# Pool setup ordering, separated loop waits, and PSUM placement of the score maxima and their transpose in a fused attention, FFN and expert kernel

A Trainium2 kernel in raw Bass, reviewed for correctness before it was run.

## The reference

~~~python
import numpy as np
import jax
import jax.numpy as jnp
def _softmax(x, axis=-1):
    return jax.nn.softmax(x, axis=axis)
def _gelu(x):
    return jax.nn.gelu(x, approximate=True)
def _silu(x):
    return jax.nn.silu(x)
def _sigmoid(x):
    return jax.nn.sigmoid(x)
def _layernorm(x, axis=-1, eps=1e-05):
    m = jnp.mean(x, axis=axis, keepdims=True)
    v = jnp.var(x, axis=axis, keepdims=True)
    return (x - m) / jnp.sqrt(v + eps)
def _scatter_add(tgt, idx, src, axis=0):
    return tgt.at[idx].add(src)
def _segment_sum(src, seg, n):
    return jax.ops.segment_sum(src, seg, n)
kernel_name = 'mk_prb_d1_jaxref_r4_564115'
def setup_inputs(seed: int=0):
    np.random.seed(seed)
    _w = jnp.asarray
    def _L0_attn_setup():
        import jax, jax.numpy as jnp
        import numpy as np
        B, S, D, H, W, FFN = (2, 1024, 256, 16, 64, 1024)
        HD = D // H
        def layer_norm(x, g, b):
            mu = x.mean(-1, keepdims=True)
            var = ((x - mu) ** 2).mean(-1, keepdims=True)
            return (x - mu) * jax.lax.rsqrt(var + 1e-05) * g + b
        def sliding_window_attn(x, Wq, bq, Wk, bk, Wv, bv, Wo, bo):
            b, s, d = x.shape
            nb = s // W
            q = (x @ Wq + bq).reshape(b, nb, W, H, HD)
            k = (x @ Wk + bk).reshape(b, nb, W, H, HD)
            v = (x @ Wv + bv).reshape(b, nb, W, H, HD)
            pad = [(0, 0), (1, 1), (0, 0), (0, 0), (0, 0)]
            kp, vp = (jnp.pad(k, pad), jnp.pad(v, pad))
            kc = jnp.concatenate([kp[:, :-2], kp[:, 1:-1], kp[:, 2:]], axis=2)
            vc = jnp.concatenate([vp[:, :-2], vp[:, 1:-1], vp[:, 2:]], axis=2)
            scale = jnp.asarray(1.0 / np.sqrt(HD), x.dtype)
            scores = jnp.einsum('bnqhd,bnkhd->bhnqk', q, kc) * scale
            i = jnp.arange(W)[:, None]
            j = jnp.arange(3 * W)[None, :]
            band = jnp.abs(i + W - j) <= W
            kidx = jnp.arange(nb)[:, None] * W - W + jnp.arange(3 * W)[None, :]
            valid = (kidx >= 0) & (kidx < s)
            mask = band[None, :, :] & valid[:, None, :]
            scores = jnp.where(mask[None, None], scores, jnp.asarray(-1000000000.0, x.dtype))
            attn = jax.nn.softmax(scores, axis=-1)
            out = jnp.einsum('bhnqk,bnkhd->bnqhd', attn, vc).reshape(b, s, d)
            return out @ Wo + bo
        key = jax.random.key(seed)
        ks = jax.random.split(key, 16)
        s = 1.0 / np.sqrt(D)
        inp = {'x': jax.random.normal(ks[0], (B, S, D), jnp.float32), 'Wq': jax.random.normal(ks[1], (D, D), jnp.float32) * s, 'bq': jnp.zeros((D,), jnp.float32), 'Wk': jax.random.normal(ks[2], (D, D), jnp.float32) * s, 'bk': jnp.zeros((D,), jnp.float32), 'Wv': jax.random.normal(ks[3], (D, D), jnp.float32) * s, 'bv': jnp.zeros((D,), jnp.float32), 'Wo': jax.random.normal(ks[4], (D, D), jnp.float32) * s, 'bo': jnp.zeros((D,), jnp.float32), 'g1': jnp.ones((D,), jnp.float32), 'b1': jnp.zeros((D,), jnp.float32), 'W1': jax.random.normal(ks[5], (D, FFN), jnp.float32) * s, 'c1': jnp.zeros((FFN,), jnp.float32), 'W2': jax.random.normal(ks[6], (FFN, D), jnp.float32) * (1.0 / np.sqrt(FFN)), 'c2': jnp.zeros((D,), jnp.float32), 'g2': jnp.ones((D,), jnp.float32), 'b2': jnp.zeros((D,), jnp.float32)}
        return inp
    _L0_attn_in = _L0_attn_setup()
    def _L0_ffn_setup():
        import jax, jax.numpy as jnp
        import numpy as np
        B, S, H, E = (2, 2048, 256, 8)
        SCALE = 0.5
        key = jax.random.key(seed)
        k1, k2 = jax.random.split(key)
        x = jax.random.normal(k1, (B, S, H), dtype=jnp.float32)
        gate_w = jax.random.normal(k2, (E, H), dtype=jnp.float32) * 0.02
        coeff = SCALE * (1.0 + 0.05 * jnp.arange(E, dtype=jnp.float32))
        expert_w = coeff[:, None, None] * jnp.eye(H, dtype=jnp.float32)
        return {'x': x, 'gate_w': gate_w, 'expert_w': expert_w}
    _L0_ffn_in = _L0_ffn_setup()
    _d = {'L0_attn_x': _L0_attn_in['x'], 'L0_attn_Wq': _L0_attn_in['Wq'], 'L0_attn_bq': _L0_attn_in['bq'], 'L0_attn_Wk': _L0_attn_in['Wk'], 'L0_attn_bk': _L0_attn_in['bk'], 'L0_attn_Wv': _L0_attn_in['Wv'], 'L0_attn_bv': _L0_attn_in['bv'], 'L0_attn_Wo': _L0_attn_in['Wo'], 'L0_attn_bo': _L0_attn_in['bo'], 'L0_attn_g1': _L0_attn_in['g1'], 'L0_attn_b1': _L0_attn_in['b1'], 'L0_attn_W1': _L0_attn_in['W1'], 'L0_attn_c1': _L0_attn_in['c1'], 'L0_attn_W2': _L0_attn_in['W2'], 'L0_attn_c2': _L0_attn_in['c2'], 'L0_attn_g2': _L0_attn_in['g2'], 'L0_attn_b2': _L0_attn_in['b2'], 'L0_ffn_gate_w': _L0_ffn_in['gate_w'], 'L0_ffn_expert_w': _L0_ffn_in['expert_w']}
    _x0 = _d['L0_attn_x']
    _d['L0_attn_x'] = jax.random.normal(jax.random.fold_in(jax.random.key(seed), 1), (8, 1024, 256), dtype=_x0.dtype)
    del _x0
    return _d
def reference(L0_attn_x, L0_attn_Wq, L0_attn_bq, L0_attn_Wk, L0_attn_bk, L0_attn_Wv, L0_attn_bv, L0_attn_Wo, L0_attn_bo, L0_attn_g1, L0_attn_b1, L0_attn_W1, L0_attn_c1, L0_attn_W2, L0_attn_c2, L0_attn_g2, L0_attn_b2, L0_ffn_gate_w, L0_ffn_expert_w):
    def _L0_attn_ref(x, Wq, bq, Wk, bk, Wv, bv, Wo, bo, g1, b1, W1, c1, W2, c2, g2, b2):
        import jax, jax.numpy as jnp
        import numpy as np
        B, S, D, H, W, FFN = (2, 1024, 256, 16, 64, 1024)
        HD = D // H
        def layer_norm(x, g, b):
            mu = x.mean(-1, keepdims=True)
            var = ((x - mu) ** 2).mean(-1, keepdims=True)
            return (x - mu) * jax.lax.rsqrt(var + 1e-05) * g + b
        def sliding_window_attn(x, Wq, bq, Wk, bk, Wv, bv, Wo, bo):
            b, s, d = x.shape
            nb = s // W
            q = (x @ Wq + bq).reshape(b, nb, W, H, HD)
            k = (x @ Wk + bk).reshape(b, nb, W, H, HD)
            v = (x @ Wv + bv).reshape(b, nb, W, H, HD)
            pad = [(0, 0), (1, 1), (0, 0), (0, 0), (0, 0)]
            kp, vp = (jnp.pad(k, pad), jnp.pad(v, pad))
            kc = jnp.concatenate([kp[:, :-2], kp[:, 1:-1], kp[:, 2:]], axis=2)
            vc = jnp.concatenate([vp[:, :-2], vp[:, 1:-1], vp[:, 2:]], axis=2)
            scale = jnp.asarray(1.0 / np.sqrt(HD), x.dtype)
            scores = jnp.einsum('bnqhd,bnkhd->bhnqk', q, kc) * scale
            i = jnp.arange(W)[:, None]
            j = jnp.arange(3 * W)[None, :]
            band = jnp.abs(i + W - j) <= W
            kidx = jnp.arange(nb)[:, None] * W - W + jnp.arange(3 * W)[None, :]
            valid = (kidx >= 0) & (kidx < s)
            mask = band[None, :, :] & valid[:, None, :]
            scores = jnp.where(mask[None, None], scores, jnp.asarray(-1000000000.0, x.dtype))
            attn = jax.nn.softmax(scores, axis=-1)
            out = jnp.einsum('bhnqk,bnkhd->bnqhd', attn, vc).reshape(b, s, d)
            return out @ Wo + bo
        a = sliding_window_attn(x, Wq, bq, Wk, bk, Wv, bv, Wo, bo)
        h = layer_norm(a + x, g1, b1)
        f = jax.nn.gelu(h @ W1 + c1) @ W2 + c2
        return layer_norm(f + h, g2, b2)
    def _L0_ffn_ref(x, gate_w, expert_w):
        import jax, jax.numpy as jnp
        import numpy as np
        B, S, H, E = (2, 2048, 256, 8)
        SCALE = 0.5
        scores = jnp.einsum('bsh,eh->bse', x, gate_w)
        chosen = jnp.argmax(scores, axis=-1)
        onehot = jax.nn.one_hot(chosen, gate_w.shape[0], dtype=x.dtype)
        expert_out = jnp.einsum('bsh,efh->bsef', x, expert_w)
        return x + jnp.einsum('bsef,bse->bsf', expert_out, onehot)
    x = L0_attn_x
    xn = _layernorm(x, axis=-1)
    x = x + _L0_attn_ref(xn, L0_attn_Wq, L0_attn_bq, L0_attn_Wk, L0_attn_bk, L0_attn_Wv, L0_attn_bv, L0_attn_Wo, L0_attn_bo, L0_attn_g1, L0_attn_b1, L0_attn_W1, L0_attn_c1, L0_attn_W2, L0_attn_c2, L0_attn_g2, L0_attn_b2) + _L0_ffn_ref(xn, L0_ffn_gate_w, L0_ffn_expert_w)
    return x
_drawn_inputs = setup_inputs
def setup_inputs(seed=0):
    import zlib
    import numpy as np
    out = dict(_drawn_inputs(seed))
    spreads = {'L0_attn_bq': (0.0, 0.8),
     'L0_attn_bk': (0.0, 2.0),
     'L0_attn_bv': (0.0, 0.294),
     'L0_attn_bo': (0.0, 0.284),
     'L0_attn_g1': (1.0, 0.2),
     'L0_attn_b1': (0.0, 0.294),
     'L0_attn_c1': (0.0, 0.524),
     'L0_attn_c2': (0.0, 0.369),
     'L0_attn_g2': (1.0, 0.2),
     'L0_attn_b2': (0.0, 0.1)}
    factors = {'L0_ffn_gate_w': 11.107}
    for name, (base, spread) in spreads.items():
        noise = np.random.default_rng([zlib.crc32(name.encode()), seed]).standard_normal(out[name].shape)
        drawn = base * np.exp(spread * noise) if base else spread * noise
        out[name] = jnp.asarray(drawn.astype(out[name].dtype))
    for name, factor in factors.items():
        out[name] = (out[name] * factor).astype(out[name].dtype)
    return out
~~~

## The kernel before

This version failed with a data race:

~~~text
RaceCondition: Serialization hazard (Pool instruction with Q7 core 2 reading SBUF partitions 32-47 then Pool instruction with Q7 core 0 reading SBUF partitions 32-47): the earlier instruction is Pool instruction #15 and engine Pool is only synchronized with Pool instructions through #14 when the current instruction issues; two Q7 cores both reading, or both writing, the same 16 SBUF partitions at the same time can corrupt data and hang the Pool engine (seen on trn2 hardware). Make the Pool engine wait for the earlier instruction's completion before it issues the current one.
Earlier instruction:
I-418 :  PL TensorScalarAffineSelect out=[dt.float32@ident_set:[[128, 128], [1, 128]]] in=[R[Pool_val_1065353216_419], dt.float32@ident_set:[[128, 128], [1, 128]]] base=0 pattern=[[-1, 128]] channel_multiplier=1 compare_op=AluOpType.not_equal fill_value=nan  update:S[pprep]++1
Current instruction:
I-422 :  PL TensorScalarAffineSelect out=[dt.float16@k_s_set+294912:[[9216, 32], [1, 9216]]] in=[R[Pool_val_1132462080_423], dt.float16@k_s_set+294912:[[9216, 32], [1, 9216]]] base=-16 pattern=[[0, 8], [0, 1152]] channel_multiplier=1 compare_op=AluOpType.not_equal fill_value=nan  update:S[pprep]++1
~~~

Parts that the change does not touch are left out, as marked.

~~~python
from contextlib import ExitStack
import concourse.bass as bass
from concourse import mybir
from concourse.alu_op_type import AluOpType as ALU
ACT = mybir.ActivationFunctionType
F32 = mybir.dt.float32
F16 = mybir.dt.float16
BF16 = mybir.dt.bfloat16
AX = mybir.AxisListType
P = 128
W = 64
HD = 16
WS = 16.0
KONE = 256.0
NEG = -1.0e30
EPS = 1e-5
LEAD = 12
LAG = 2
class Count:
    def __init__(self, sem, per, credit=0):
        self.sem, self.per, self.credit = sem, per, credit
    def wait(self, eng, b, k):
        k = max(k, 0)
        if isinstance(b, int) and b * self.per + k <= 0:
            return
        eng.wait_ge(self.sem, b * self.per + (k + self.credit))
def build(nc, x, Wq, bq_c, Wk, bk_c, Wv, bv, Wo, bo, g1_c, b1, W1, c1_c, W2, c2, g2, b2, gateT, expT, b1_c, out):
    NB, S, D = x.shape
    F = W1.shape[1]
    E = gateT.shape[1]
    H = D // HD
    T = S // P
    DC = D // P
    FC = F // P
    HALF = S // 2
    TH = T // 2
    G = H // 4
    STEPS = G * T
    WIN = 3 * W
    QW = 4 * W
    EXP_SCALE = HD ** -0.5 / (WS * WS)
    VW = 32
    x_v = x.rearrange("b (t p) d -> b p t d", p=P)
    out_v = out.rearrange("b (t p) d -> b p t d", p=P)
    res_dram = nc.dram_tensor("res_dram", (NB, P, T, D), F32, kind="Internal").ap()
    max_dram = nc.dram_tensor("max_dram", (G, 4, S), F16, kind="Internal").ap()
    with ExitStack() as ctx:
        def sb(name, shape, dt):
            return ctx.enter_context(nc.sbuf_tensor(name, shape, dt))
        def count(name, per, credit=0):
            return Count(ctx.enter_context(nc.semaphore(name)), per, credit)
        ident = sb("ident", [P, P], F32)
        mask = sb("mask", [P, 3, WIN], BF16)
        ones16 = sb("ones16", [P, P], F16)
        wqk_h, wqk_l = sb("wqk_h", [P, DC, 2 * D], F16), sb("wqk_l", [P, DC, 2 * D], F16)
# ... lines 56 to 64 left out
        c1c = sb("c1c", [P, FC], F32)
        bc = sb("bc", [P, 4, D], F32)
        iota8 = sb("iota8", [P, E], F32)
        neghalf = sb("neghalf", [P, T], F32)
        x_sb = sb("x_sb", [P, T, D], F32)
        xn = sb("xn", [P, T, D], F32)
        xnbo = sb("xnbo", [P, T, D], F32)
        res_r = sb("res_r", [P, T, D], F32)
        tr_h, tr_l = sb("tr_h", [P, DC, S], F16), sb("tr_l", [P, DC, S], F16)
        pool1 = sb("pool1", [P, 2, 4, S], F16)
        pool0 = sb("pool0", [P, 2, 8, HALF], F16)
        pool2 = sb("pool2", [P, 3 * 4 * QW], F32)
        q_s = sb("q_s", [P, H, S + 2 * W], F16)
        k_s = sb("k_s", [P, H // 2, S + 2 * W], F16)
        v_a = sb("v_a", [P, T, H, VW], F32)
        m_sb = sb("m_sb", [P, H, T], F32)
        mT = sb("mT", [4 * T, G, P], F16)
        junk = sb("junk", [P, WIN], BF16)
        sc = sb("sc", [P, T, E], F32)
        oh = sb("oh", [P, T, E], F32)
        oh2 = sb("oh2", [P, T, E], F32)
        mx8 = sb("mx8", [P, 2, T], F32)
        rec = sb("rec", [P, T, H], F32)
        st = sb("st", [P, 3, T, 6], F32)
        mv = sb("mv", [P, 3, T, 2], F32)
        ve = sb("ve", [P, 3, T], F32)
        rs = sb("rs", [P, 3, T], F32)
        nm = sb("nm", [P, 2, T], F32)
        ftmp = sb("ftmp", [P, 2, D], F32)
        qk_h, qk_l = pool1[:, 0], pool1[:, 1]
        gH = [pool0[:, 0], pool1[:, 0].rearrange("p a (c t) -> p (a c) t", c=2)]
        gL = [pool0[:, 1], pool1[:, 1].rearrange("p a (c t) -> p (a c) t", c=2)]
        oT = pool0[:, :, :, :].rearrange("p a c t -> p (a c t)").bitcast(F32).rearrange("p (g t) -> p g t", g=G)
        prob = pool2[:, :].rearrange("p (s h q) -> p s h q", s=3, h=4)
        n1 = pool2[:, 0:T * D].rearrange("p (t d) -> p t d", t=T)
# ... lines 100 to 104 left out
        bank = [ctx.enter_context(nc.psum_tensor(f"bank{i}", [P, 512], F32)) for i in range(8)]
        SB, TB, OB, MB = bank[0:2], bank[2:4], bank[4:6], bank[6:8]
        w_in = count("w_in", 0)
        prep = count("prep", 0)
        pprep = count("pprep", 0)
        prep_mm = count("prep_mm", 0)
        x_in = count("x_in", 16)
        bn0, ag0, ve0, rs0, nm0 = (count(n, k) for n, k in (("bn0", T), ("ag0", T), ("ve0", 1), ("rs0", 1), ("nm0", 1)))
        xn_rdy = count("xn_rdy", T)
        xT_ps, xT_h, xT_l = count("xT_ps", 4), count("xT_h", 4), count("xT_l", 4)
        qk_ps, qk_hi, qk_lo = count("qk_ps", 8), count("qk_hi", 8), count("qk_lo", 8)
        v_ps, v_ev = count("v_ps", T), count("v_ev", 2 * T)
        onehot = count("onehot", 6)
        res_p = count("res_p", 3)
        ex_ps, ex_ev = count("ex_ps", T * E // 2), count("ex_ev", T * E)
        NSTACK = 98
        stack = count("stack", 16 * NSTACK)
        res_st, res_in, out_st = count("res_st", 16), count("res_in", 16), count("out_st", 16)
        S_ps, mx = count("S_ps", 2 * STEPS), count("mx", 2 * STEPS)
        mT_ps, mT_ev, mrow = count("mT_ps", G), count("mT_ev", G), count("mrow", 32 * G)
        mx_st = count("mx_st", 16 * G)
        ST_ps, ex_done, masked, pv = (count(n, k) for n, k in (("ST_ps", 2 * STEPS), ("exp_done", 2 * STEPS), ("masked", 2 * STEPS), ("pv", STEPS)))
        oT_ev = count("oT_ev", 2 * G)
        t1_ps, rc, att, t2_ps, aT_ev, wo_ps = (count(n, T) for n in ("t1_ps", "rc", "att", "t2_ps", "aT_ev", "wo_ps"))
        r1, bn1, ag1, ve1, rs1, nm1, n1_rdy = (count(n, k) for n, k in (("r1", T), ("bn1", T), ("ag1", T), ("ve1", 1), ("rs1", 1), ("nm1", 1), ("n1_rdy", T)))
        nT_ps, nT_h, nT_l = count("nT_ps", 4), count("nT_h", 4), count("nT_l", 4)
        u_ps, gel, g_hi, g_lo = (count(n, 2 * FC) for n in ("u_ps", "gel", "g_hi", "g_lo"))
        f_ps, bn2, ag2, ve2, rs2, f1 = (count(n, T) for n in ("f_ps", "bn2", "ag2", "ve2", "rs2", "f1"))
        f2 = count("f2", T)
        block = ctx.enter_context(nc.Block())
        def wcols(k, w):
            return stage[:, k:k + w]
        SQK = wcols(0, 2 * DC * D).rearrange("p (w c d) -> p w c d", w=2, c=DC)
        SVG = wcols(1024, DC * (D + E)).rearrange("p (c d) -> p c d", c=DC)
        SW1 = x_sb[:, :, :].rearrange("p t d -> p (t d)").rearrange("p (c f) -> p c f", c=DC)
        SW2 = xn[:, :, :].rearrange("p t d -> p (t d)").rearrange("p (c d) -> p c d", c=FC)
        SEX = [t[:, :, :].rearrange("p t d -> p (t d)").rearrange("p (e d) -> p e d", e=E) for t in (xnbo, res_r)]
        b1r = stage[:, 1552:1552 + DC]
        @block.sync
        def _(sp):
            def c_in(src, p=P):
                return src.rearrange("(c p) d -> p c d", p=p)
            n = 0
            for dst, src in (
                (SQK[:, 0], c_in(Wq)), (SQK[:, 1], c_in(Wk)), (SVG[:, :, 0:D], c_in(Wv)),
                (SVG[:, :, D:D + E], c_in(gateT)), (wo[:, :, :], c_in(Wo)),
                (SW1, c_in(W1)), (SW2, c_in(W2)),
# ... lines 152 to 191 left out
            def max_rows(b, g):
                mT_ev.wait(sp, b, g + 1)
                sp.dma_start(max_dram[g].rearrange("h (t c) -> (h t) c", t=T), mT[:, g, :]).then_inc(mx_st.sem, 16)
                mx_st.wait(sp, b, 16 * (g + 1))
                for a in range(2):
# ... lines 197 to 202 left out
            def turn(b, last):
                load_res(b)
                if not last:
                    load_x(b + 1)
                for g in range(1, G):
                    max_rows(b, g)
                if not last:
                    stacks(b + 1)
                    store_res(b + 1)
                    max_rows(b + 1, 0)
                store_out(b)
            load_x(0)
            stacks(0)
            store_res(0)
            max_rows(0, 0)
            with sp.Fori(0, NB - 1) as b:
                turn(b, False)
            turn(NB - 1, True)
            out_st.wait(sp, NB - 1, 16)
        @block.gpsimd
        def _(pool):
            done = 0
            def step(ins):
                nonlocal done
                ins.then_inc(pprep.sem, 1)
                done += 1
            step(nc.gpsimd.memset(ident[:, :], 0.0))
            step(nc.gpsimd.memset(mask[:, :, :], 0.0))
            step(nc.gpsimd.memset(q_s[:, :, :], 0.0))
            step(nc.gpsimd.memset(k_s[:, :, :], 0.0))
            step(nc.gpsimd.memset(v_a[:, :, :, :], 0.0))
            step(nc.gpsimd.memset(ones16[:, :], 1.0))
            step(nc.gpsimd.memset(neghalf[:, :], -0.5))
            step(nc.gpsimd.memset(rowb[:, :], 0.0))
            step(nc.gpsimd.iota(iota8[:, :], pattern=[[1, E]], base=-E, channel_multiplier=0, allow_small_or_imprecise_dtypes=True))
            pool.wait_ge(pprep.sem, done)
            step(nc.gpsimd.affine_select(out=ident[:, :], in_=ident[:, :], compare_op=ALU.not_equal, fill=1.0,
                                         base=0, pattern=[[-1, P]], channel_multiplier=1))
            step(nc.gpsimd.memset(v_a[:, :, :, HD:HD + 1], 1.0))
            for r in (3 * HD, W + 3 * HD):
                q = r - HD
                step(nc.gpsimd.affine_select(out=k_s[q:q + 32, :, :], in_=k_s[q:q + 32, :, :], compare_op=ALU.not_equal,
                                             fill=KONE, base=-HD, pattern=[[0, H // 2], [0, S + 2 * W]],
                                             channel_multiplier=1))
            for a in range(2):
                part = mask[W * a:W * a + W, :, :]
                step(nc.gpsimd.affine_select(out=part, in_=part, compare_op=ALU.is_ge, fill=NEG, base=0,
                                             pattern=[[0, 3], [1, WIN]], channel_multiplier=-1))
                pool.wait_ge(pprep.sem, done)
                step(nc.gpsimd.affine_select(out=part, in_=part, compare_op=ALU.is_ge, fill=NEG, base=2 * W,
                                             pattern=[[0, 3], [-1, WIN]], channel_multiplier=1))
                pool.wait_ge(pprep.sem, done)
            step(nc.gpsimd.memset(mask[0:W, 0, 0:W], NEG))
            step(nc.gpsimd.memset(mask[W:P, 2, 2 * W:WIN], NEG))
            assert done == N_PPREP
            def rstd(b, i, veps, rsd, t=None):
                if t is None:
                    veps.wait(pool, b, 1)
                    nc.gpsimd.tensor_tensor(rs[:, i, :], ve[:, i, :], neghalf[:, :], ALU.pow).then_inc(rsd.sem, 1)
                else:
                    veps.wait(pool, b, t + 1)
                    nc.gpsimd.tensor_tensor(rs[:, i, t:t + 1], ve[:, i, t:t + 1], neghalf[:, 0:1],
                                            ALU.pow).then_inc(rsd.sem, 1)
            def band(b, k):
                ex_done.wait(pool, b, 2 * k + 2)
                p = prob[:, k % 3, :, 0:2 * W]
                nc.gpsimd.affine_select(out=p, in_=p, compare_op=ALU.is_ge, fill=0.0, base=0,
                                        pattern=[[0, 4], [1, 2 * W]], channel_multiplier=-1).then_inc(masked.sem, 1)
                p = prob[:, k % 3, :, 2 * W:QW]
                nc.gpsimd.affine_select(out=p, in_=p, compare_op=ALU.is_ge, fill=0.0, base=0,
                                        pattern=[[0, 4], [-1, 2 * W]], channel_multiplier=1).then_inc(masked.sem, 1)
            def residual(b):
                xn_rdy.wait(pool, b, T)
                r1.wait(pool, b, 0)
                nc.gpsimd.tensor_tensor(xnbo[:, :, :], xn[:, :, :], bc[:, 0:1, :].broadcast_to([P, T, D]),
                                        ALU.add).then_inc(res_p.sem, 1)
                nc.gpsimd.tensor_tensor(x_sb[:, :, :], x_sb[:, :, :], xn[:, :, :], ALU.add).then_inc(res_p.sem, 1)
                res_p.wait(pool, b, 2)
                nc.gpsimd.tensor_tensor(x_sb[:, :, :], x_sb[:, :, :], bc[:, 3:4, :].broadcast_to([P, T, D]),
                                        ALU.add).then_inc(res_p.sem, 1)
            def turn(b, last):
                for k in range(STEPS):
                    band(b, k)
                    if k == 24 and not last:
                        rstd(b + 1, 0, ve0, rs0)
                rstd(b, 1, ve1, rs1)
                if not last:
                    residual(b + 1)
                for t in range(T):
                    rstd(b, 2, ve2, rs2, t)
            pool.wait_ge(w_in.sem, 16 * N_W)
            pool.wait_ge(prep.sem, N_PREP)
            rstd(0, 0, ve0, rs0)
            residual(0)
            with pool.Fori(0, NB - 1) as b:
                turn(b, False)
            turn(NB - 1, True)
        @block.vector
        def _(dve):
            dve.wait_ge(w_in.sem, 16 * N_W)
            dve.wait_ge(pprep.sem, N_PPREP)
            done = 0
            def step(ins, wait=False):
                nonlocal done
                ins.then_inc(prep.sem, 1)
                done += 1
                if wait:
                    dve.wait_ge(prep.sem, done)
            def split(hi, lo, src, scale=WS):
                step(nc.vector.tensor_scalar(hi, src, scale, None, ALU.mult), wait=True)
                step(nc.vector.scalar_tensor_tensor(out=lo, in0=src, scalar=scale, in1=hi, op0=ALU.mult,
                                                    op1=ALU.subtract))
            for c in range(DC):
# ... lines 316 to 319 left out
            split(w2_h[:, :, :], w2_l[:, :, :], SW2)
            step(nc.vector.tensor_scalar(bqk[:, :], bqk[:, :], WS, None, ALU.mult))
            step(nc.vector.tensor_tensor(rows[:, 0], rows[:, 0], rows[:, 1], ALU.add), wait=True)
            step(nc.vector.tensor_scalar(rowb[0:1, :], rows[0:1, 0], WS, None, ALU.mult))
            step(nc.vector.tensor_scalar(rows[32:33, 1], rows[32:33, 0], WS, None, ALU.mult), wait=True)
            step(nc.vector.tensor_copy(rowb[32:33, :], rows[32:33, 1]), wait=True)
            step(nc.vector.tensor_tensor(rowb[32:33, :], rows[32:33, 1], rowb[32:33, :], ALU.subtract))
            dve.wait_ge(prep_mm.sem, 1)
            step(nc.vector.tensor_tensor(c1c[:, :], c1c[:, :], MB[0][:, 0:FC], ALU.add))
            for c in range(DC):
                step(nc.vector.tensor_scalar(SW1[:, c], SW1[:, c], cols[:, 0, c:c + 1], None, ALU.mult), wait=True)
                split(w1_h[:, c], w1_l[:, c], SW1[:, c])
                step(nc.vector.tensor_scalar(ftmp[:, 0, 0:P], ident[:, :], cols[:, 0, c:c + 1], None, ALU.mult), wait=True)
                split(dg_h[:, c], dg_l[:, c], ftmp[:, 0, 0:P])
                dve.wait_ge(prep.sem, done)
            assert done == N_PREP, done
            dve.wait_ge(prep.sem, done)
            def bn(b, i, t, src, bnc, k):
                nc.vector.bn_stats(st[:, i, t, :], src).then_inc(bnc.sem, 1)
            def c1_stage(b):
                x_in.wait(dve, b, 16)
                for t in range(T):
                    bn(b, 0, t, x_sb[:, t, :], bn0, t)
                bn0.wait(dve, b, T)
                for t in range(T):
                    nc.vector.bn_aggr(mv[:, 0, t, :], st[:, 0, t, :]).then_inc(ag0.sem, 1)
                ag0.wait(dve, b, T)
                nc.vector.tensor_scalar(ve[:, 0, :], mv[:, 0, :, 1], EPS, None, ALU.add).then_inc(ve0.sem, 1)
                rs0.wait(dve, b, 1)
                nc.vector.scalar_tensor_tensor(out=nm[:, 0, :], in0=mv[:, 0, :, 0], scalar=-1.0, in1=rs[:, 0, :],
                                               op0=ALU.mult, op1=ALU.mult).then_inc(nm0.sem, 1)
            def c2_stage(b):
                for u in range(4):
                    hf, c = divmod(u, DC)
                    xT_h.wait(dve, b, u + 1)
                    s = slice(hf * HALF, hf * HALF + HALF)
                    nc.vector.tensor_tensor(tr_l[:, c, s], MB[u % 2][:, :], tr_h[:, c, s], ALU.subtract).then_inc(xT_l.sem, 1)
                for u in range(8):
                    o, hf = divmod(u, 2)
                    qk_hi.wait(dve, b, u + 1)
                    s = slice(hf * HALF, hf * HALF + HALF)
# ... lines 361 to 382 left out
                onehot.wait(dve, b, 5)
                nc.vector.tensor_scalar(oh[:, :, :], oh[:, :, :], 1.0 / WS, None, ALU.mult).then_inc(onehot.sem, 1)
                onehot.wait(dve, b, 6)
                res_p.wait(dve, b, 3)
                for u in range(T * E // 2):
                    t, pr = divmod(u, E // 2)
                    ex_ps.wait(dve, b, u + 1)
                    for j in range(2):
                        e = 2 * pr + j
                        if e:
                            ex_ev.wait(dve, b, 2 * u + j)
                        nc.vector.scalar_tensor_tensor(
                            out=x_sb[:, t, :], in0=TB[u % 2][:, j * D:j * D + D], scalar=oh[:, t, e:e + 1],
                            in1=x_sb[:, t, :], op0=ALU.mult, op1=ALU.add).then_inc(ex_ev.sem, 1)
            def maxima(b, j):
                g, t = divmod(j, T)
                v = 0 if t == 0 else 2 if t == T - 1 else 1
                for pu in range(2):
                    u = 2 * j + pu
                    S_ps.wait(dve, b, u + 1)
                    for i in range(2):
                        h = 4 * g + 2 * pu + i
                        ins = nc.vector.tensor_tensor_reduce(
                            out=junk[:, :], in0=SB[u % 2][:, i * WIN:i * WIN + WIN], in1=mask[:, v, :], scale=1.0,
                            scalar=-3.0e38, op0=ALU.add, op1=ALU.max, accum_out=m_sb[:, h, t:t + 1])
                    ins.then_inc(mx.sem, 1)
            def max_cols(b, g):
                mT_ps.wait(dve, b, g + 1)
                nc.vector.tensor_scalar(mT[:, g, :], SB[g % 2][0:4 * T, 384:384 + P], -1.0 / KONE, None,
                                        ALU.mult).then_inc(mT_ev.sem, 1)
            def normalize(b, t):
                t1_ps.wait(dve, b, t + 1)
                o = MB[t % 2][:, :].rearrange("p (h w) -> p h w", h=H)
                nc.vector.reciprocal(rec[:, t, :], o[:, :, HD]).then_inc(rc.sem, 1)
                rc.wait(dve, b, t + 1)
                t2_ps.wait(dve, b, t - 1)
                nc.vector.tensor_tensor(attn[:, t % 2, :].rearrange("p (h d) -> p h d", h=H), o[:, :, 0:HD],
                                        rec[:, t, :].unsqueeze(2).broadcast_to([P, H, HD]), ALU.mult).then_inc(att.sem, 1)
            def b_sum(b, t):
                wo_ps.wait(dve, b, t + 1)
                nc.vector.tensor_tensor(n1[:, t, :], OB[t % 2][:, 0:D], xnbo[:, t, :], ALU.add).then_inc(r1.sem, 1)
                r1.wait(dve, b, t + 1)
                bn(b, 1, t, n1[:, t, :], bn1, t)
            def b_stage(b):
                for s in range(T + 4):
                    if s < T:
                        normalize(b, s)
                    if s >= 4:
                        b_sum(b, s - 4)
                bn1.wait(dve, b, T)
                for t in range(T):
                    nc.vector.bn_aggr(mv[:, 1, t, :], st[:, 1, t, :]).then_inc(ag1.sem, 1)
                ag1.wait(dve, b, T)
                nc.vector.tensor_scalar(ve[:, 1, :], mv[:, 1, :, 1], EPS, None, ALU.add).then_inc(ve1.sem, 1)
                rs1.wait(dve, b, 1)
                nc.vector.scalar_tensor_tensor(out=nm[:, 1, :], in0=mv[:, 1, :, 0], scalar=-1.0, in1=rs[:, 1, :],
                                               op0=ALU.mult, op1=ALU.mult).then_inc(nm1.sem, 1)
            def f_stats(b, t):
                f_ps.wait(dve, b, t + 1)
                bn(b, 2, t, OB[t % 2][:, 0:D], bn2, t)
                bn2.wait(dve, b, t + 1)
                nc.vector.bn_aggr(mv[:, 2, t, :], st[:, 2, t, :]).then_inc(ag2.sem, 1)
                ag2.wait(dve, b, t + 1)
                nc.vector.tensor_scalar(ve[:, 2, t:t + 1], mv[:, 2, t, 1:2], EPS * WS * WS, None, ALU.add).then_inc(ve2.sem, 1)
            def f_out(b, t):
                nc.vector.scalar_tensor_tensor(out=ftmp[:, t % 2, :], in0=OB[t % 2][:, 0:D], scalar=mv[:, 2, t, 0:1],
                                               in1=bc[:, 2, :], op0=ALU.subtract, op1=ALU.mult).then_inc(f1.sem, 1)
                f1.wait(dve, b, t + 1)
                rs2.wait(dve, b, t + 1)
                nc.vector.scalar_tensor_tensor(out=res_r[:, t, :], in0=ftmp[:, t % 2, :], scalar=rs[:, 2, t:t + 1],
                                               in1=res_r[:, t, :], op0=ALU.mult, op1=ALU.add).then_inc(f2.sem, 1)
            def pair(b, u):
                hf, c = divmod(u, FC)
                gel.wait(dve, b, u + 1)
                nc.vector.tensor_copy(gH[hf][:, c, :], g32[:, u % 2, :]).then_inc(g_hi.sem, 1)
                g_hi.wait(dve, b, u + 1)
                nc.vector.tensor_tensor(gL[hf][:, c, :], g32[:, u % 2, :], gH[hf][:, c, :], ALU.subtract).then_inc(g_lo.sem, 1)
            def d_stage(b, last):
                for u in range(4):
                    hf, c = divmod(u, DC)
                    nT_h.wait(dve, b, u + 1)
                    s = slice(hf * HALF, hf * HALF + HALF)
                    nc.vector.tensor_tensor(tr_l[:, c, s], MB[u % 2][:, :], tr_h[:, c, s], ALU.subtract).then_inc(nT_l.sem, 1)
                for u in range(2 * FC):
                    if u == FC and not last:
                        stack.wait(dve, b + 1, 16 * NSTACK)
                    pair(b, u)
                    if u >= FC and u % 2 and not last:
                        maxima(b + 1, (u - FC) // 2)
                res_in.wait(dve, b, 16)
                for t in range(T):
                    f_stats(b, t)
                    if not last:
                        maxima(b + 1, 4 + t)
                        if t == 6:
                            max_cols(b + 1, 0)
                    f_out(b, t)
            def turn(b, last):
                for k in range(STEPS + LAG):
                    if k + LEAD < STEPS:
                        maxima(b, k + LEAD)
                    if k % T == 5 and k < 3 * T:
                        max_cols(b, k // T + 1)
                    if k == 24 and not last:
                        c1_stage(b + 1)
                b_stage(b)
                if not last:
                    c2_stage(b + 1)
                d_stage(b, last)
# ... lines 492 to 500 left out
        def _(act):
            act.wait_ge(prep.sem, N_PREP)
            def norm(b, i, src, dst, rdy):
                for t in range(T):
                    nc.scalar.activation(dst[:, t, :], src[:, t, :], ACT.Identity, bias=nm[:, i, t:t + 1],
                                         scale=rs[:, i, t:t + 1]).then_inc(rdy.sem, 1)
            def c1_stage(b):
                nm0.wait(act, b, 1)
                res_p.wait(act, b, 0)
                norm(b, 0, x_sb, xn, xn_rdy)
            def c2_stage(b):
                for u in range(4):
                    hf, c = divmod(u, DC)
                    xT_ps.wait(act, b, u + 1)
                    nc.scalar.activation(tr_h[:, c, hf * HALF:hf * HALF + HALF], MB[u % 2][:, :], ACT.Copy).then_inc(xT_h.sem, 1)
                for u in range(8):
                    o, hf = divmod(u, 2)
# ... lines 518 to 520 left out
            def exps(b, k):
                if k >= 3:
                    pv.wait(act, b, k - 2)
                for pu in range(2):
                    u = 2 * k + pu
                    ST_ps.wait(act, b, u + 1)
                    nc.scalar.activation(prob[:, k % 3, 2 * pu:2 * pu + 2, :], TB[u % 2][:, :].rearrange("p (h q) -> p h q", h=2),
                                         ACT.Exp, scale=EXP_SCALE).then_inc(ex_done.sem, 1)
            def heads_out(b, g, hf):
                pv.wait(act, b, T * g + (5 if hf == 0 else T))
                nc.scalar.activation(oT[:, g, hf * HALF:hf * HALF + HALF], OB[hf][:, :], ACT.Copy).then_inc(oT_ev.sem, 1)
            def turn(b, last):
                for k in range(STEPS + LAG):
# ... lines 534 to 537 left out
                    if k > LAG and (k - LAG) % T == 0:
                        heads_out(b, (k - LAG) // T - 1, 1)
                    if k == 30 and not last:
                        c1_stage(b + 1)
                heads_out(b, G - 1, 1)
# ... lines 543 to 548 left out
                norm(b, 1, n1, n1, n1_rdy)
                if not last:
                    c2_stage(b + 1)
                for u in range(4):
                    hf, c = divmod(u, DC)
                    nT_ps.wait(act, b, u + 1)
                    nc.scalar.activation(tr_h[:, c, hf * HALF:hf * HALF + HALF], MB[u % 2][:, :], ACT.Copy).then_inc(nT_h.sem, 1)
                for u in range(2 * FC):
                    c = u % FC
                    u_ps.wait(act, b, u + 1)
                    g_lo.wait(act, b, u - 1)
                    nc.scalar.activation(g32[:, u % 2, :], TB[u % 2][:, :], ACT.Gelu_apprx_tanh, bias=c1c[:, c:c + 1],
                                         scale=1.0 / WS).then_inc(gel.sem, 1)
            c1_stage(0)
            c2_stage(0)
            with act.Fori(0, NB - 1) as b:
                turn(b, False)
            turn(NB - 1, True)
        @block.tensor
        def _(pe):
            pe.wait_ge(w_in.sem, 16 * N_W)
            for f in range(FC):
                for c in range(DC):
                    mm = nc.tensor.matmul(MB[0][:, f:f + 1], SW1[:, c, f * P:f * P + P], cols[:, 1, c:c + 1],
                                          start=(c == 0), stop=(c == DC - 1))
            mm.then_inc(prep_mm.sem, 1)
            pe.wait_ge(pprep.sem, N_PPREP)
            pe.wait_ge(prep.sem, N_PREP)
            def triple(dst, lh, ll, rh, rl, start, stop):
                n = len(lh)
                for c in range(n):
                    nc.tensor.matmul(dst, lh[c], rh[c], start=start and c == 0, stop=False)
                    nc.tensor.matmul(dst, lh[c], rl[c], start=False, stop=False)
                for c in range(n):
                    mm = nc.tensor.matmul(dst, ll[c], rh[c], start=False, stop=stop and c == n - 1)
                return mm
            def transposes(src, u, ps):
                hf, c = divmod(u, DC)
                for tt in range(TH):
                    mm = nc.tensor.transpose(MB[u % 2][:, tt * P:tt * P + P], src[:, hf * TH + tt, c * P:c * P + P], ident[:, :])
                mm.then_inc(ps.sem, 1)
            def c2_stage(b, first):
                for u in range(4):
                    xn_rdy.wait(pe, b, TH * (u // DC) + TH)
                    if u < 2 and not first:
                        att.wait(pe, b - 1, T)
                    if u >= 2:
# ... lines 596 to 607 left out
                for t in range(T):
                    if t >= 2:
                        v_ev.wait(pe, b, 2 * (t - 1))
                    elif not first:
                        r1.wait(pe, b - 1, T)
                    s = slice(t * P, t * P + P)
# ... lines 614 to 627 left out
            def scores(b, j):
                g, t = divmod(j, T)
                if j == 0:
                    stack.wait(pe, b, 16 * NSTACK)
                for pu in range(2):
                    u = 2 * j + pu
                    mx.wait(pe, b, u - 1)
                    for i in range(2):
                        h = 4 * g + 2 * pu + i
                        for bl in range(2):
                            w0 = (2 * t + bl) * W
                            mm = nc.tensor.matmul(SB[u % 2][W * bl:W * bl + W, i * WIN:i * WIN + WIN],
                                                  q_s[:, h, W + w0:2 * W + w0], k_s[:, h // 2, w0:w0 + WIN],
                                                  start=True, stop=True)
                    mm.then_inc(S_ps.sem, 1)
            def max_cols(b, g):
                mx.wait(pe, b, 2 * T * (g + 1))
                nc.tensor.transpose(SB[g % 2][0:4 * T, 384:384 + P], m_sb[:, 4 * g:4 * g + 4, :].rearrange("p h t -> p (h t)"),
                                    ident[:, :]).then_inc(mT_ps.sem, 1)
            def scores_t(b, k):
                g, t = divmod(k, T)
                if t == 0:
                    mrow.wait(pe, b, 32 * (g + 1))
                for pu in range(2):
                    u = 2 * k + pu
                    if u >= 2:
                        ex_done.wait(pe, b, u - 1)
                    for i in range(2):
                        h = 4 * g + 2 * pu + i
                        mm = nc.tensor.matmul(TB[u % 2][:, i * QW:i * QW + QW], k_s[:, h // 2, W + t * P:W + t * P + P],
                                              q_s[:, h, t * P:t * P + QW], start=True, stop=True)
                    mm.then_inc(ST_ps.sem, 1)
            def values(b, k):
                g, t = divmod(k, T)
                masked.wait(pe, b, 2 * k + 2)
# ... lines 663 to 670 left out
                for hf in range(2):
                    a, z = max(lo, hf * HALF), min(hi, hf * HALF + HALF)
                    if a >= z:
                        continue
                    first = t == 0 if hf == 0 else t == TH - 1
                    last = t == TH if hf == 0 else t == T - 1
                    for hl in range(4):
                        q0 = a - (t * P - W)
                        mm = nc.tensor.matmul(OB[hf][32 * hl:32 * hl + 32, a - hf * HALF:z - hf * HALF],
                                              v_a[:, t, 4 * g + hl, :], prob[:, k % 3, hl, q0:q0 + z - a],
                                              start=first, stop=last, skip_group_check=True)
                mm.then_inc(pv.sem, 1)
            def b_stage(b):
                for s in range(T + 4):
                    if s < T:
                        t = s
                        if t == 0:
                            oT_ev.wait(pe, b, 2 * G)
                        if t >= 2:
                            att.wait(pe, b, t - 1)
                        for g in range(G):
                            mm = nc.tensor.transpose(MB[t % 2][:, g * P:g * P + P], oT[:, g, t * P:t * P + P], ident[:, :])
                        mm.then_inc(t1_ps.sem, 1)
                    if 2 <= s < T + 2:
                        t = s - 2
                        att.wait(pe, b, t + 1)
                        if t >= 2:
                            aT_ev.wait(pe, b, t - 1)
                        for c in range(DC):
                            mm = nc.tensor.transpose(TB[t % 2][:, c * P:c * P + P], attn[:, t % 2, c * P:c * P + P], ident[:, :])
                        mm.then_inc(t2_ps.sem, 1)
                    if s >= 4:
                        t = s - 4
                        aT_ev.wait(pe, b, t + 1)
                        if t >= 2:
                            r1.wait(pe, b, t - 1)
                        for c in range(DC):
                            mm = nc.tensor.matmul(OB[t % 2][:, 0:D], aT[:, t % 2, c, :], wo[:, c, :], start=(c == 0), stop=(c == DC - 1))
                        mm.then_inc(wo_ps.sem, 1)
            def w1_unit(b, u, last):
                hf, f = divmod(u, FC)
                nT_l.wait(pe, b, DC * hf + DC)
                if u >= 2:
                    gel.wait(pe, b, u - 1)
                elif not last:
                    ex_ev.wait(pe, b + 1, T * E)
                s = slice(hf * HALF, hf * HALF + HALF)
# ... lines 718 to 721 left out
            def w2_tile(b, t, last):
                hf = t // TH
                g_lo.wait(pe, b, FC * (hf + 1))
                if t >= 2:
                    f1.wait(pe, b, t - 1)
                elif not last:
                    v_ev.wait(pe, b + 1, 2 * T)
                dst = OB[t % 2][:, 0:D]
                nc.tensor.matmul(dst, ones16[:, :], rowb[:, :], start=True, stop=False)
                s = slice(t * P, t * P + P)
                for c in range(DC):
# ... lines 733 to 737 left out
            def d_stage(b, last):
                for u in range(4):
                    n1_rdy.wait(pe, b, TH * (u // DC) + TH)
                    if u >= 2:
                        nT_l.wait(pe, b, u - 1)
                    elif not last:
                        xT_l.wait(pe, b + 1, 4)
                    transposes(n1, u, nT_ps)
                for u in range(2 * FC):
                    w1_unit(b, u, last)
                    if u >= FC and u % 2 and not last:
                        scores(b + 1, (u - FC) // 2)
                for t in range(T):
                    w2_tile(b, t, last)
                    if not last:
                        if t == 6:
                            max_cols(b + 1, 0)
                        scores(b + 1, 4 + t)
            def turn(b, last):
# ... lines 757 to 765 left out
                b_stage(b)
                if not last:
                    c2_stage(b + 1, False)
                d_stage(b, last)
# ... lines 770 to 777 left out
N_W = 20
N_PREP = 37
N_PPREP = 19
_INS = ["L0_attn_x", "L0_attn_Wq", "L0_attn_bq", "L0_attn_Wk", "L0_attn_bk", "L0_attn_Wv", "L0_attn_bv", "L0_attn_Wo",
        "L0_attn_bo", "L0_attn_g1", "L0_attn_b1", "L0_attn_W1", "L0_attn_c1", "L0_attn_W2", "L0_attn_c2",
        "L0_attn_g2", "L0_attn_b2", "L0_ffn_gate_w", "L0_ffn_expert_w"]
def kernel(**inputs):
# ... lines 785 to 790 left out
    def add(name, a):
        a = _np.ascontiguousarray(a)
        arrays[f"in_{name}"] = a
        args.append(nc.dram_tensor(f"in_{name}", a.shape, _mybir.dt.from_np(a.dtype), kind="ExternalInput").ap())
# ... lines 795 to 805 left out
    args.append(nc.dram_tensor("out_0", shape, _mybir.dt.float32, kind="ExternalOutput").ap())
# ... lines 807 to 810 left out
~~~

## The change

The setup phase on the Pool engine now waits for each of its own instructions before issuing the next, so two Q7 cores never touch the same partitions at once. Waits that precede `affine_select`, `bn_aggr` and `tensor_tensor_reduce` in the batch loop are followed by a `sem_inc` on a spare semaphore, `passed`, which keeps the wait apart from the instruction. The elementwise result of the maxima goes back over its own scores in PSUM, so the shared `junk` tile disappears. The transposed maxima move from spare columns of the score banks to the `MB` banks, which are idle during attention, and a wait on `mT_ev` guards their later reuse.

~~~diff
--- before.py
+++ after.py
@@ -18,13 +18,15 @@
 LAG = 2
 class Count:
     def __init__(self, sem, per, credit=0):
         self.sem, self.per, self.credit = sem, per, credit
-    def wait(self, eng, b, k):
+    def wait(self, eng, b, k, apart=None):
         k = max(k, 0)
         if isinstance(b, int) and b * self.per + k <= 0:
             return
         eng.wait_ge(self.sem, b * self.per + (k + self.credit))
+        if apart is not None:
+            eng.sem_inc(apart, 1)
 def build(nc, x, Wq, bq_c, Wk, bk_c, Wv, bv, Wo, bo, g1_c, b1, W1, c1_c, W2, c2, g2, b2, gateT, expT, b1_c, out):
     NB, S, D = x.shape
     F = W1.shape[1]
     E = gateT.shape[1]
@@ -78,9 +80,8 @@
         k_s = sb("k_s", [P, H // 2, S + 2 * W], F16)
         v_a = sb("v_a", [P, T, H, VW], F32)
         m_sb = sb("m_sb", [P, H, T], F32)
         mT = sb("mT", [4 * T, G, P], F16)
-        junk = sb("junk", [P, WIN], BF16)
         sc = sb("sc", [P, T, E], F32)
         oh = sb("oh", [P, T, E], F32)
         oh2 = sb("oh2", [P, T, E], F32)
         mx8 = sb("mx8", [P, 2, T], F32)
@@ -130,8 +131,9 @@
         nT_ps, nT_h, nT_l = count("nT_ps", 4), count("nT_h", 4), count("nT_l", 4)
         u_ps, gel, g_hi, g_lo = (count(n, 2 * FC) for n in ("u_ps", "gel", "g_hi", "g_lo"))
         f_ps, bn2, ag2, ve2, rs2, f1 = (count(n, T) for n in ("f_ps", "bn2", "ag2", "ve2", "rs2", "f1"))
         f2 = count("f2", T)
+        passed = ctx.enter_context(nc.semaphore("passed"))
         block = ctx.enter_context(nc.Block())
         def wcols(k, w):
             return stage[:, k:k + w]
         SQK = wcols(0, 2 * DC * D).rearrange("p (w c d) -> p w c d", w=2, c=DC)
@@ -225,8 +227,9 @@
             def step(ins):
                 nonlocal done
                 ins.then_inc(pprep.sem, 1)
                 done += 1
+                pool.wait_ge(pprep.sem, done)
             step(nc.gpsimd.memset(ident[:, :], 0.0))
             step(nc.gpsimd.memset(mask[:, :, :], 0.0))
             step(nc.gpsimd.memset(q_s[:, :, :], 0.0))
             step(nc.gpsimd.memset(k_s[:, :, :], 0.0))
@@ -234,9 +237,8 @@
             step(nc.gpsimd.memset(ones16[:, :], 1.0))
             step(nc.gpsimd.memset(neghalf[:, :], -0.5))
             step(nc.gpsimd.memset(rowb[:, :], 0.0))
             step(nc.gpsimd.iota(iota8[:, :], pattern=[[1, E]], base=-E, channel_multiplier=0, allow_small_or_imprecise_dtypes=True))
-            pool.wait_ge(pprep.sem, done)
             step(nc.gpsimd.affine_select(out=ident[:, :], in_=ident[:, :], compare_op=ALU.not_equal, fill=1.0,
                                          base=0, pattern=[[-1, P]], channel_multiplier=1))
             step(nc.gpsimd.memset(v_a[:, :, :, HD:HD + 1], 1.0))
             for r in (3 * HD, W + 3 * HD):
@@ -247,12 +249,10 @@
             for a in range(2):
                 part = mask[W * a:W * a + W, :, :]
                 step(nc.gpsimd.affine_select(out=part, in_=part, compare_op=ALU.is_ge, fill=NEG, base=0,
                                              pattern=[[0, 3], [1, WIN]], channel_multiplier=-1))
-                pool.wait_ge(pprep.sem, done)
                 step(nc.gpsimd.affine_select(out=part, in_=part, compare_op=ALU.is_ge, fill=NEG, base=2 * W,
                                              pattern=[[0, 3], [-1, WIN]], channel_multiplier=1))
-                pool.wait_ge(pprep.sem, done)
             step(nc.gpsimd.memset(mask[0:W, 0, 0:W], NEG))
             step(nc.gpsimd.memset(mask[W:P, 2, 2 * W:WIN], NEG))
             assert done == N_PPREP
             def rstd(b, i, veps, rsd, t=None):
@@ -263,9 +263,9 @@
                     veps.wait(pool, b, t + 1)
                     nc.gpsimd.tensor_tensor(rs[:, i, t:t + 1], ve[:, i, t:t + 1], neghalf[:, 0:1],
                                             ALU.pow).then_inc(rsd.sem, 1)
             def band(b, k):
-                ex_done.wait(pool, b, 2 * k + 2)
+                ex_done.wait(pool, b, 2 * k + 2, apart=passed)
                 p = prob[:, k % 3, :, 0:2 * W]
                 nc.gpsimd.affine_select(out=p, in_=p, compare_op=ALU.is_ge, fill=0.0, base=0,
                                         pattern=[[0, 4], [1, 2 * W]], channel_multiplier=-1).then_inc(masked.sem, 1)
                 p = prob[:, k % 3, :, 2 * W:QW]
@@ -339,9 +339,9 @@
             def c1_stage(b):
                 x_in.wait(dve, b, 16)
                 for t in range(T):
                     bn(b, 0, t, x_sb[:, t, :], bn0, t)
-                bn0.wait(dve, b, T)
+                bn0.wait(dve, b, T, apart=passed)
                 for t in range(T):
                     nc.vector.bn_aggr(mv[:, 0, t, :], st[:, 0, t, :]).then_inc(ag0.sem, 1)
                 ag0.wait(dve, b, T)
                 nc.vector.tensor_scalar(ve[:, 0, :], mv[:, 0, :, 1], EPS, None, ALU.add).then_inc(ve0.sem, 1)
@@ -398,18 +398,18 @@
                 g, t = divmod(j, T)
                 v = 0 if t == 0 else 2 if t == T - 1 else 1
                 for pu in range(2):
                     u = 2 * j + pu
-                    S_ps.wait(dve, b, u + 1)
+                    S_ps.wait(dve, b, u + 1, apart=passed)
                     for i in range(2):
                         h = 4 * g + 2 * pu + i
                         ins = nc.vector.tensor_tensor_reduce(
-                            out=junk[:, :], in0=SB[u % 2][:, i * WIN:i * WIN + WIN], in1=mask[:, v, :], scale=1.0,
+                            out=SB[u % 2][:, i * WIN:i * WIN + WIN], in0=SB[u % 2][:, i * WIN:i * WIN + WIN], in1=mask[:, v, :], scale=1.0,
                             scalar=-3.0e38, op0=ALU.add, op1=ALU.max, accum_out=m_sb[:, h, t:t + 1])
                     ins.then_inc(mx.sem, 1)
             def max_cols(b, g):
                 mT_ps.wait(dve, b, g + 1)
-                nc.vector.tensor_scalar(mT[:, g, :], SB[g % 2][0:4 * T, 384:384 + P], -1.0 / KONE, None,
+                nc.vector.tensor_scalar(mT[:, g, :], MB[g % 2][0:4 * T, 0:P], -1.0 / KONE, None,
                                         ALU.mult).then_inc(mT_ev.sem, 1)
             def normalize(b, t):
                 t1_ps.wait(dve, b, t + 1)
                 o = MB[t % 2][:, :].rearrange("p (h w) -> p h w", h=H)
@@ -428,9 +428,9 @@
                     if s < T:
                         normalize(b, s)
                     if s >= 4:
                         b_sum(b, s - 4)
-                bn1.wait(dve, b, T)
+                bn1.wait(dve, b, T, apart=passed)
                 for t in range(T):
                     nc.vector.bn_aggr(mv[:, 1, t, :], st[:, 1, t, :]).then_inc(ag1.sem, 1)
                 ag1.wait(dve, b, T)
                 nc.vector.tensor_scalar(ve[:, 1, :], mv[:, 1, :, 1], EPS, None, ALU.add).then_inc(ve1.sem, 1)
@@ -439,9 +439,9 @@
                                                op0=ALU.mult, op1=ALU.mult).then_inc(nm1.sem, 1)
             def f_stats(b, t):
                 f_ps.wait(dve, b, t + 1)
                 bn(b, 2, t, OB[t % 2][:, 0:D], bn2, t)
-                bn2.wait(dve, b, t + 1)
+                bn2.wait(dve, b, t + 1, apart=passed)
                 nc.vector.bn_aggr(mv[:, 2, t, :], st[:, 2, t, :]).then_inc(ag2.sem, 1)
                 ag2.wait(dve, b, t + 1)
                 nc.vector.tensor_scalar(ve[:, 2, t:t + 1], mv[:, 2, t, 1:2], EPS * WS * WS, None, ALU.add).then_inc(ve2.sem, 1)
             def f_out(b, t):
@@ -641,9 +641,9 @@
                                                   start=True, stop=True)
                     mm.then_inc(S_ps.sem, 1)
             def max_cols(b, g):
                 mx.wait(pe, b, 2 * T * (g + 1))
-                nc.tensor.transpose(SB[g % 2][0:4 * T, 384:384 + P], m_sb[:, 4 * g:4 * g + 4, :].rearrange("p h t -> p (h t)"),
+                nc.tensor.transpose(MB[g % 2][0:4 * T, 0:P], m_sb[:, 4 * g:4 * g + 4, :].rearrange("p h t -> p (h t)"),
                                     ident[:, :]).then_inc(mT_ps.sem, 1)
             def scores_t(b, k):
                 g, t = divmod(k, T)
                 if t == 0:
@@ -685,8 +685,9 @@
                     if s < T:
                         t = s
                         if t == 0:
                             oT_ev.wait(pe, b, 2 * G)
+                            mT_ev.wait(pe, b, G)
                         if t >= 2:
                             att.wait(pe, b, t - 1)
                         for g in range(G):
                             mm = nc.tensor.transpose(MB[t % 2][:, g * P:g * P + P], oT[:, g, t * P:t * P + P], ident[:, :])
~~~

## The check

The check is the build for the chip, then a run in the instruction-level simulator with its race detector on. The run must end, and the outputs must be finite and agree with the reference within bounds. The ways it can end:

A. it passes
B. a data race: two accesses to the same memory (SBUF, PSUM or DRAM) that nothing orders, a PSUM bank conflict among them
C. a semaphore race: a wait that different increments can meet, or an increment or clear that is not ordered with a wait and can change what the wait sees
D. deadlock or hang: instructions wait on each other for ever, whether the build finds the cycle, the simulator stops, or the run times out
E. NaN or inf turns up in an output or on the way
F. wrong values: finite, but they differ from the reference by more than the check allows
G. a read of memory that was never written or still holds another tile's data, or an access out of bounds
H. the build refuses the kernel: no space, an operand or instruction that the hardware rules do not allow, or a check of the builder such as low-precision accumulation
I. the chip stops the program with an error

## The review, before the run

**Pool setup.** The reported hazard was the full-height select on `ident` followed by a select starting at partition 32, which maps partitions 32-47 to another core. `step` now ends with `pool.wait_ge(pprep.sem, done)`, so every setup instruction completes before the next issues. That includes the last `memset(mask[W:P, ...])` before the loop.
- Count: 8 memsets, 1 iota, 1 select on `ident`, 1 memset of `v_a`, 2 selects on `k_s`, 4 on `mask`, 2 memsets. The total is 19, equal to `N_PPREP`.
- Later Pool work (`rstd`, `band`, `residual`) always starts at partition 0, so the core mapping does not shift. The dependent third add in `residual` waits `res_p` at 2.

**Semaphore `passed`.** Pool and DVE both increment it, and nothing waits on it, so no wait can be met by the wrong increment. Over 8 batches it gets 8·(32 + 1 + 64 + 1 + 8) = 848 increments. `stack` already reaches 12544. The preceding `wait_ge` still orders everything after it on that engine. It brings the semaphores to about 66.

**Score banks, now written by DVE.**
- Output and `in0` are the same fp32 slice, a legal 4-byte PSUM write. Only one tensor input is in PSUM, since `mask` is in SBUF.
- The two instructions of a unit use columns 0-191 and 192-383. The second carries `mx`, and DVE is in order.
- PE reuses `SB[u % 2]` after `mx.wait(pe, b, u - 1)`, which means units 0 to u-2 are finished. This covers the new write as well as the old read.
- Before the next batch's stage reuses any bank, PE has passed `max_cols(b, 3)`, which waits for `mx` at 64, all units of the batch.
- The maximum is still taken before output rounding. Its fp16 shift is common to a query's keys and cancels in softmax.

**`MB` banks, the largest change.** Each writer and its predecessor:
- `max_cols(b+1, 0)` into `MB[0]` at t = 6 of `d_stage`. The earlier users are the `nT` transposes. `w1_unit` made PE wait `nT_l` at 4, and DVE's `nT_l` work follows ACT's `nT_h`.
- `max_cols(b, 1)` into `MB[1]`: same predecessor, same wait.
- `max_cols(b, 2)` into `MB[0]`: PE waits `mx` at 48, so maxima j = 23 is done. DVE issued that after its read for g = 0.
- `max_cols(b, 3)` into `MB[1]`: PE waits `mx` at 64, done at DVE step k = 19. The read for g = 1 was at k = 5.
- `b_stage` transposes reuse both banks after the new `mT_ev.wait(pe, b, G)`. DVE reaches its fourth `mT_ev` at k = 21, before its own `b_stage`, so there is no cycle.
- Batch 0: the `xT` reads precede the maxima on DVE, and PE waits `mx` at 16.
- The q/k projection code is not shown. `d_stage` reuses `MB` after only `xT_l`, which indicates the projections use other banks.

Leaving `SB` also removes a bank conflict: the transpose used to enter a bank whose later scores DVE might still be reading.

**Shapes and initialisation.** The transpose of `m_sb`, [128, 32], fills `MB[g % 2][0:32, 0:128]`, exactly what DVE reads. The visible code has no other use of `junk`.

**DMA rows.** `mrow` gains 32 per group. Group g+1's rows need an `mT_ev` that follows PE's wait for group g, so their increments cannot mix.

**Least trust.** The `sem_inc` calls are the least certain construct. They rest on the builder accepting that call on both engines and on the separation being what these instructions need. Beyond that, the known failure was in setup, so it gives no evidence about the batch loop under the race detector. Hidden lines could hold another hazard there. Expert selection by argmax is sensitive to rounding, but it is unchanged and uses split fp16 products.

Chances: A 0.60, B 0.14, C 0.05, D 0.04, E 0.01, F 0.05, G 0.01, H 0.08, I 0.02.

Forecast: A.

## The result

The version passed the check.

## Why

**What the runs decide.** The earlier version stopped at setup, on a Pool pair: a select on `ident` over all partitions, then one on `k_s` starting at partition 32. The tool gave partitions 32-47 to core 2 in the first and to core 0 in the second. This version passed, so that hazard is closed and nothing else in the check fails.

**Pool setup.** `step` now ends with `pool.wait_ge(pprep.sem, done)`, so each setup instruction has completed before the next issues. The count is 8 memsets, an iota, a select, a memset, 2 selects on `k_s`, 4 on `mask` and 2 memsets. That is 19, which matches `N_PPREP = 19`. A select or memset added outside `step` could bring such an overlap back where its start partition differs from its neighbour's.

**Maxima written over their scores.** The two reductions of a unit use columns 0-191 and 192-383, and the second carries `ins.then_inc(mx.sem, 1)`. In `scores`, PE takes a bank again only after `mx.wait(pe, b, u - 1)`, which covers unit u-2, the last unit in that bank. The next matmuls have `start=True`, so what DVE left there is overwritten. With the increment on the first reduction, PE could write columns DVE was still reading.

**Transposed maxima in `MB`.** Both sides moved together: PE writes `MB[g % 2][0:4 * T, 0:P]` and DVE reads the same slice. Moving one side alone would have made DVE read columns that this transpose had not written.
- Group 0 of the next batch enters `MB[0]` in `d_stage` at t = 6. By then `w1_unit` has waited for `nT_l` at 4, so the earlier readers are done.
- Group 2 waits for `mx` at 48, so maxima j = 23 are finished. DVE issues those at k = 11, after its group 0 read, which is in the previous `d_stage` for every batch but the first; the first batch's read is in lines left out.
- Group 3 waits for `mx` at 64, reached at k = 19, after the group 1 read at k = 5.
- The `b_stage` transposes follow `mT_ev.wait(pe, b, G)`. DVE reaches its fourth `mT_ev` increment at k = 21, before its own `b_stage`, so no cycle forms.

**The spare semaphore.** Nothing waits on `passed`, so its increments cannot meet a wait wrongly.

**What is not settled.**
- Whether the batch loop of the earlier version would have failed: not run, since it stopped at setup. By the code its old place was exposed. At t = 6 in `d_stage`, PE had issued units up to 19 and knew `mx` only at 18. DVE could still be reading unit 18 in `SB[0]` while the transpose wrote columns 384-511 of that bank.
- Whether the `sem_inc` calls, or dropping `junk`, were needed: not run.
- Whether the new `mT_ev` wait was needed: not run. `scores_t` already waits on `mrow`, which appears to follow `mT_ev` through `max_rows`, but the lines that raise `mrow` are left out.
- PE's turn body is also left out, so its exact order there is inferred.

## On a chip

The Trainium skill's ScalarE page, "ScalarE: Activation LUTs", measures `exp` up to 165 ULP off on trn2, and the outputs would need comparing again on a chip. Nothing shown is a run on a chip, so timing there is open as well.

## The review in hindsight

The forecast was right. Two steps carried it: the count of setup steps to 19 with a completion wait after each, and the walk through the writers of `MB[0]` and `MB[1]` around the moved transposes, with the `mx`, `nT_l` and `mT_ev` values that separate each from the earlier reader.

It also named `sem_inc` as its least certain construct, which the check then accepted, and rightly said that a failure in setup gives no evidence about the loop.

Two remarks stand as statements where they are inferences. "Leaving `SB` also removes a bank conflict" can be counted out from `mx.wait(pe, b, u - 1)`, but no run showed that conflict. The sentence that PE has passed `max_cols(b, 3)` before the next batch's stage reuses any bank rests on PE's turn body, which is left out.

The review credits the new `mT_ev` wait with guarding `MB` and does not note that `mrow` probably orders the same accesses already. Its conclusion does not change.

## What to carry to other kernels

On the Pool engine, compare the start partition of each instruction with those of all earlier ones not yet waited for, not just the one directly before it: when they differ, a different Q7 core may serve the same partitions, so put a completion wait between the two. When a result moves to another PSUM bank, list each earlier and later user of that bank and find the semaphore value that separates each pair. Guard by bank and quadrant, because the Trainium skill's "PSUM — Partial Sum Buffer" page says that two engines on disjoint columns of one bank and quadrant still collide.
